# A change to a kernel

A Trainium2 kernel in raw Bass. Each change is traced through the code before it is run; then its result is given, and at the end why.

## The inputs

From the reference program:

~~~python
kernel_name = 'mk_xattn_ffn_d4_seqx_r4_2f8135'
~~~

The reference program's inputs, by name, type and shape:

~~~text
x: float32 [8, 112, 512]
ctx_2048: float32 [8, 375, 512]
mask_BxSx4224_bf0: bool [8, 112, 1056]
L0_xattn_wq: float32 [512, 512]
L0_xattn_wk: float32 [512, 512]
L0_xattn_wv: float32 [512, 512]
L0_xattn_wo: float32 [512, 512]
L0_ffn_w_gate: float32 [2048, 512]
L0_ffn_w_up: float32 [2048, 512]
L0_ffn_w_down: float32 [512, 2048]
L1_xattn_wq: float32 [512, 2048]
L1_xattn_wk: float32 [512, 512]
L1_xattn_wv: float32 [512, 512]
L1_xattn_wo: float32 [2048, 512]
L1_xattn_wk_ctx: float32 [512, 512]
L1_xattn_wv_ctx: float32 [512, 512]
L1_xattn_q_norm_w: float32 [128]
L1_xattn_k_norm_w: float32 [128]
L1_ffn_w_gate: float32 [2048, 512]
L1_ffn_w_up: float32 [2048, 512]
L1_ffn_w_down: float32 [512, 2048]
L2_xattn_Wq: float32 [512, 512]
L2_xattn_Wg: float32 [512, 512]
L2_xattn_bg: float32 [512]
L2_xattn_Wkv: float32 [1024, 512]
L2_xattn_Wo: float32 [512, 512]
L2_ffn_weight: float32 [512, 512]
L2_ffn_bias: float32 [512]
L3_xattn_wq: float32 [512, 512]
L3_xattn_bq: float32 [512]
L3_xattn_wkv: float32 [1024, 512]
L3_xattn_bkv: float32 [1024]
L3_xattn_wp: float32 [512, 512]
L3_xattn_bp: float32 [512]
L3_ffn_gate_cp: float32 [8134]
L3_ffn_up_cp: float32 [8134]
L3_ffn_down_cp: float32 [8134]
~~~

## The kernel

This version passes the check below. Parts that the changes do not touch are left out, as marked.

~~~python
from contextlib import ExitStack
import concourse.bass as bass
from concourse import mybir
F32 = mybir.dt.float32
BF16 = mybir.dt.bfloat16
ALU = mybir.AluOpType
ACT = mybir.ActivationFunctionType
AX = mybir.AxisListType.X
RADD = bass.bass_isa.ReduceOp.add
P = 128
NB, T, D = 8, 112, 512
S, SP, NS = 375, 125, 3
KT = D // P
SK = S + T
F = 2048
FT, FC = F // P, F // 512
HD, NH, NG = 128, 16, 4
HW = 32
# ... lines 19 to 26 left out
        self.sem_filled, self.sem_drained = filled, drained
        slot = {n: banks[j % len(banks)][0] for j, (n, _) in enumerate(order)}
        self.bank = {n: banks[j % len(banks)][1] for j, (n, _) in enumerate(order)}
        self.count, self.before, last = {}, {}, {}
# ... lines 31 to 35 left out
    def wait_filled(self, eng, b, n):
        eng.wait_ge(self.sem_filled, self.count[b, n])
    def wait_drained(self, eng, b, n):
        eng.wait_ge(self.sem_drained, self.count[b, n])
    def wait_free(self, eng, b, n):
        if self.before[b, n] is not None:
            eng.wait_ge(self.sem_drained, self.before[b, n])
class Chain:
    def __init__(self, sem):
        self.eng, self.sem, self.n = None, sem, 0
# ... lines 46 to 55 left out
    def get(self, n, /, rows=P, dt=F32, **dims):
        words = n if dt is F32 else (n + 1) // 2
        assert self.at + words <= self.region.shape[1], (self.at + words, self.region.shape)
        v = self.region[0:rows, self.at:self.at + words]
        self.at += words
        if dt is not F32:
            v = v.bitcast(dt)
        if dims:
            names = " ".join(dims)
            v = v.rearrange(f"p ({names}) -> p {names}", **dims)
        return v
# ... lines 67 to 69 left out
        ins = pe.transpose(dst, src, idn[0:k, 0:k])
    return ins
def product(pe, dst, pairs):
    for k, (lhs, rhs) in enumerate(pairs):
        ins = pe.matmul(dst, lhs, rhs, start=k == 0, stop=k == len(pairs) - 1)
    return ins
def build(nc, io, out, upto=8):
    with ExitStack() as ctx:
# ... lines 78 to 82 left out
        def sem(name):
            if name not in sems:
                sems[name] = ctx.enter_context(nc.semaphore(name))
            return sems[name]
        psum = ctx.enter_context(nc.psum_tensor("psum", [P, 8 * 512], F32))
        bank = [psum[:, i * 512:(i + 1) * 512] for i in range(8)]
# ... lines 89 to 109 left out
        tok = sm.get(64)
# ... lines 111 to 121 left out
        def rings(stage, a_banks, a_order, d_banks, d_order, o_banks=None, o_order=None, tiles=NB):
# ... lines 123 to 145 left out
        def ln_stats(dve, link, n, b, x=None):
# ... lines 147 to 150 left out
        def ln_power(pool, link, n, b, rows=T):
            k = NB * n + b
            pool.wait_ge(sem("variance"), k + 1)
            link(pool.tensor_scalar(rv[0:rows, k % 2, 0:1], mv[0:rows, k % 2, 1:2], 1.0, LN_EPS, ALU.mult, ALU.add))
            pool.tensor_tensor(rv[0:rows, k % 2, 1:2], rv[0:rows, k % 2, 0:1], neghalf[0:rows, 0:1],
                               ALU.pow).then_inc(sem("rstd"), 1)
# ... lines 157 to 196 left out
        def context_part():
# ... lines 198 to 207 left out
            kc, sq, kn, low, ex = (A.get(D, rows=SP) for _ in range(5))
# ... lines 209 to 213 left out
            ss, ssp, rk = tok[0:SP, 0:4], tok[0:SP, 4:8], tok[0:SP, 8:12]
# ... lines 215 to 260 left out
            def pe(pe):
                for b in range(NB):
                    pe.wait_ge(sem(f"context_ctxT{b % 2}"), 16 * (b // 2 + 1))
                    for name in steps:
# ... lines 265 to 287 left out
                        else:
# ... lines 289 to 292 left out
                            for c in range(2):
                                cols = slice((2 * j + c) * P, (2 * j + c + 1) * P)
# ... lines 295 to 406 left out
            def pool(pool):
# ... lines 408 to 411 left out
                for b in range(NB):
                    for s in range(NS):
                        pool.wait_ge(sem("context_squares"), NS * b + s + 1)
                        link(pool.tensor_scalar(ssp, ss, 1.0 / HD, 1e-6, ALU.mult, ALU.add))
                        pool.tensor_tensor(rk, ssp, neghalf[0:SP, :], ALU.pow).then_inc(sem("context_norms"), 1)
# ... lines 417 to 431 left out
        def weights_part():
# ... lines 433 to 443 left out
            def group(k):
                return (k % 2, k // 2, k // 2) if k < 32 else (2, k - 32, k - 16)
# ... lines 446 to 505 left out
            def act(act):
# ... lines 507 to 521 left out
                for k in range(NGROUP):
# ... lines 523 to 530 left out
                    if k == 32:
                        act.wait_ge(sem("weights_raw"), 16 * 3)
                        act.activation(w2below, w2raw, ACT.Abs, accum_out=wsum[:, 6, 0:1]).then_inc(sem("w2_abs"), 1)
# ... lines 534 to 539 left out
            def dve(dve):
                link = dve_chain.on(dve)
                for k in range(NGROUP):
# ... lines 543 to 547 left out
                    for j in range(4):
                        cols, t = slice(j * P, (j + 1) * P), 4 * g + j
# ... lines 550 to 552 left out
                    for j in range(4):
                        cols, t = slice(j * P, (j + 1) * P), 4 * g + j
# ... lines 555 to 599 left out
        def attention0(stage, n):
# ... lines 601 to 607 left out
            ctxV = A.get(2 * NS * D, rows=SP, s=2, n=NS, e=D)
            vnew = A.get(2 * D, rows=T, s=2, e=D)
            prob = A.get(SK, rows=T)
            probT = A.get(4 * T, i=4, t=T)
            o = A.get(D, rows=T)
            oT = A.get(KT * T, kt=KT, t=T)
            nmax, total, inv = tok[0:T, 0:1], tok[0:T, 2:4], tok[0:T, 4:5]
# ... lines 615 to 622 left out
            def sync(sp, batches):
                if 0 in batches:
                    x_ready(sp, n)
                for b in batches:
# ... lines 627 to 631 left out
                    sp.dma_start(ctxV[:, b % 2], io.ctx[b].rearrange("(n p) d -> p n d", p=SP)
                                 ).then_inc(sem(f"{stage}_ctxV{b % 2}"), 16)
            def pe(pe):
# ... lines 635 to 639 left out
                for b0, b1, b2 in iterations(3):
                    for w, g in ((wq, "q"), (wk, "k")):
                        if b1 is not None:
# ... lines 643 to 645 left out
                            for m in range(KT):
                                ins = product(pe, dst[:, m * T:(m + 1) * T],
                                              [(w[:, kt, m * P:(m + 1) * P], xnT[:, kt, :]) for kt in range(KT)])
                            ins.then_inc(act_ring.sem_filled, 1)
                    if b2 is not None:
# ... lines 651 to 653 left out
                        transposes(pe, [(dst[0:k, i * T:(i + 1) * T], prob[:, k0:k0 + k])
                                        for i, (k0, k) in enumerate(KEYS)], ident
                                   ).then_inc(dve_ring.sem_filled, 1)
                    if b1 is not None:
                        dve_ring.wait_free(pe, b1, "v")
                        product(pe, dve_ring.bank["v"][0:T, :], [(xnT[:, kt, :], wv[:, kt, :]) for kt in range(KT)]
                                ).then_inc(dve_ring.sem_filled, 1)
                    if b2 is not None:
# ... lines 662 to 665 left out
                        product(pe, dve_ring.bank["o"][0:T, :],
                                [(probT[0:k, i, :], ctxV[:, b2 % 2, i, :] if i < NS else vnew[:, b2 % 2, :])
# ... lines 668 to 673 left out
                    if b1 is not None:
# ... lines 675 to 678 left out
                        product(pe, dst[:, 0:S], [(qT[:, kt, :], ctxT[:, b1 % 2, kt, :]) for kt in range(KT)])
                        product(pe, dst[:, S:SK], [(qT[:, kt, :], kT[:, kt, :]) for kt in range(KT)]
                                ).then_inc(act_ring.sem_filled, 1)
                    if b2 is not None:
                        dve_ring.wait_drained(pe, b2, "o")
                        act_ring.wait_free(pe, b2, "oT")
                        transposes(pe, [(act_ring.bank["oT"][:, kt * T:(kt + 1) * T], o[:, kt * P:(kt + 1) * P])
                                        for kt in range(KT)], ident).then_inc(act_ring.sem_filled, 1)
                        act_ring.wait_drained(pe, b2, "oT")
                        dve_ring.wait_free(pe, b2, "y")
                        product(pe, dve_ring.bank["y"][0:T, :], [(oT[:, kt, :], wo[:, kt, :]) for kt in range(KT)]
                                ).then_inc(dve_ring.sem_filled, 1)
            def act(act):
                x_ready(act, n)
                def drain(b, g, dst):
                    act_ring.wait_filled(act, b, g)
                    act.copy(dst, act_ring.bank[g][:, 0:KT * T].rearrange("p (m t) -> p m t", m=KT)
                             ).then_inc(act_ring.sem_drained, 1)
                for b0, b1, b2 in iterations(3):
                    if b1 is not None:
                        drain(b1, "q", qT)
                        drain(b1, "k", kT)
                    if b0 is not None:
                        drain(b0, "xnT", xnT)
                    if b1 is not None:
                        act.wait_ge(sem(f"{stage}_max"), b1 + 1)
                        if b1 >= 2:
                            act.wait_ge(sem(f"{stage}_inverse"), b1 - 1)
                        act.activation(prob, act_ring.bank["s"][0:T, 0:SK], ACT.Exp, bias=nmax, scale=scale,
                                       accum_out=total[:, b1 % 2:b1 % 2 + 1]).then_inc(act_ring.sem_drained, 1)
                    if b2 is not None:
                        drain(b2, "oT", oT)
            def dve(dve):
# ... lines 712 to 714 left out
                for b0, b1, b2 in iterations(3):
                    if b2 is not None:
                        dve_ring.wait_filled(dve, b2, "pT")
                        src = dve_ring.bank["pT"]
                        dve.tensor_copy(probT[0:SP, 0:NS, :], src[0:SP, 0:NS * T].rearrange("p (i t) -> p i t", i=NS))
                        dve.tensor_copy(probT[0:T, NS, :], src[0:T, NS * T:4 * T]).then_inc(dve_ring.sem_drained, 1)
                    if b1 is not None:
                        dve_ring.wait_filled(dve, b1, "v")
                        dve.tensor_copy(vnew[:, b1 % 2, :], dve_ring.bank["v"][0:T, :]).then_inc(dve_ring.sem_drained, 1)
                    if b2 is not None:
                        act_ring.wait_drained(dve, b2, "s")
                        dve.reciprocal(inv, total[:, b2 % 2:b2 % 2 + 1]).then_inc(sem(f"{stage}_inverse"), 1)
                        dve.wait_ge(sem(f"{stage}_inverse"), b2 + 1)
                        dve_ring.wait_filled(dve, b2, "o")
                        dve.tensor_scalar(o, dve_ring.bank["o"][0:T, :], inv, None, ALU.mult
# ... lines 730 to 742 left out
            def pool(pool):
                x_ready(pool, n)
                link = pool_chain.on(pool)
                for b in range(NB):
                    ln_power(pool, link, n, b)
            return dict(load=load_weights, sync=sync, pe=pe, act=act, dve=dve, pool=pool)
        def ternary_ffn(stage, n, m0, qb, silu, hadamard):
# ... lines 750 to 767 left out
            amax, cx, rx = tok[0:T, 0:2], tok[0:T, 2:6], tok[0:T, 6:7]
            half, ch, chr_, hmax = tok[0:T, 7:9], tok[0:T, 9:12], tok[0:T, 12:13], tok[0:T, 13:17]
            hm, rh, ysc = tok[0:T, 17:18], tok[0:T, 18:19], tok[0:T, 20:22]
# ... lines 771 to 792 left out
            def pe(pe):
                x_ready(pe, n)
                pe.wait_ge(sem(f"{stage}_weights"), 16 * (3 + H))
                for bs in iterations(3 + H):
                    b0, b1, b2, b3 = bs[0], bs[1], bs[2], bs[2 + H]
                    for c in range(FC):
                        if b1 is not None:
                            act_ring.wait_drained(pe, b1, "xiT")
                            for w, ring, g in ((wg, act_ring, f"g{c}"), (wu, dve_ring, f"u{c}")):
                                ring.wait_free(pe, b1, g)
                                product(pe, ring.bank[g][0:T, :],
# ... lines 804 to 813 left out
                    if hadamard:
                        for c in range(FC):
                            if b2 is not None:
                                act_ring.wait_drained(pe, b2, f"h{c}")
                                act_ring.wait_free(pe, b2, f"w{c}")
                                for j in range(4):
                                    ins = product(pe, act_ring.bank[f"w{c}"][0:T, j * P:(j + 1) * P],
# ... lines 821 to 831 left out
                    if b3 is not None:
                        act_ring.wait_drained(pe, b3, f"hi{FC - 1}")
                        dve_ring.wait_free(pe, b3, "y")
                        product(pe, dve_ring.bank["y"][0:T, :], [(hiT[:, ft, :], wd[:, ft, :]) for ft in range(FT)]
# ... lines 836 to 876 left out
            def dve(dve):
# ... lines 878 to 880 left out
                def quantize_x(b):
# ... lines 882 to 885 left out
                    link(dve.reciprocal(rx, cx[:, s:s + 1]))
                    link(dve.tensor_scalar(half[:, s:s + 1], cx[:, s:s + 1], ws[0:T, m0:m0 + 1], 0.5, ALU.mult, ALU.mult))
                    c3 = ch[:, b % 3:b % 3 + 1]
                    if silu:
                        link(dve.scalar_tensor_tensor(chr_, cx[:, s:s + 1], half[:, s:s + 1],
                                                      ws[0:T, m0 + 1:m0 + 2], ALU.mult, ALU.mult))
                        dve.tensor_scalar(c3, chr_, float(F) ** -0.5, None, ALU.mult
# ... lines 893 to 900 left out
                def quantize_h(b, src):
# ... lines 902 to 905 left out
                    link(dve.reciprocal(rh, hm))
# ... lines 907 to 957 left out
            def pool(pool):
                x_ready(pool, n)
                link = pool_chain.on(pool)
                for b in range(NB):
                    ln_power(pool, link, n, b)
            return dict(load=load, sync=lambda sp: None, pe=pe, act=act, dve=dve, pool=pool)
        def attention1(stage, n):
            R = Area(R1)
            wq = R.get(WF, kt=KT, f=F)
            kT = R.get(NG * S, g=NG, k=S)
            kTn = R.get(2 * NG * T, s=2, g=NG, t=T)
# ... lines 969 to 975 left out
            raw = A.get(D, rows=T)
            sq = A.get(D, rows=T)
            r1, r2 = A.get(2 * D, rows=T, s=2, e=D), A.get(D, rows=T)
            qT = A.get(2 * 4 * T, s=2, h=4, t=T)
            ctxV = A.get(NS * D, rows=SP, n=NS, e=D)
# ... lines 981 to 987 stand in the diff
            ss, ssp = tok[0:T, 0:4], tok[0:T, 4:8]
            rk = tok[0:T, 8:12]
# ... lines 990 to 997 stand in the diff
                k = 4 * g + h + ahead
                return i - 1 + k // NH, k % NH
            def live(item):
                return 0 <= item[0] < NB
            slots = [(g, h) for g in range(NG) for h in range(4)]
            turn = {}
            act_order, act_banks, dve_order, dve_banks, rotations = [], [], [], [], []
            for g, h in slots:
                def fill(order, banks, name, b, place):
                    order.append((name, -b))
                    banks.append(place)
                if h == 0:
                    b, j = group(0, g, 1)
                    fill(act_order, act_banks, f"qT{j}", b, 3)
                b, j = head(0, g, h, 0)
                fill(act_order, act_banks, f"s{j}", b, j % 2)
                b, j = head(0, g, h, -2)
                fill(dve_order, dve_banks, f"pT{j}", b, 4 + j % 2)
                if h == 0:
                    b, j = group(0, g, 2)
                    fill(act_order, act_banks, f"q{j}", b, 2)
                    rotations.append((f"q{j}", -b))
                if h == 2:
                    if g == 1:
                        fill(act_order, act_banks, "xnT", 0, 3)
                    if g == 2:
                        fill(act_order, act_banks, "kn", 0, 2)
                        rotations.append(("kn", 0))
# ... lines 1026 to 1037 stand in the diff
                        turn[i - lag, name] = len(turn)
            act_ring, dve_ring = rings(stage, act_banks, act_order, dve_banks, dve_order)
            updates.append(dve_ring)
            def load_early(sp):
                updates[0].wait_drained(sp, NB - 1, "y")
# ... lines 1043 to 1049 left out
            def sync(sp, load_next):
# ... lines 1051 to 1053 left out
                sp.dma_start(cq, io.qnw.to_broadcast([T, P])).then_inc(sem(f"{stage}_tables"), 16)
                sp.dma_start(ck, io.knw_row.to_broadcast([T, P])).then_inc(sem(f"{stage}_tables"), 16)
                for b in range(NB):
                    if b == 2:
                        load_next(sp)
                    for g in range(NG):
                        cols, k = slice(g * HD, (g + 1) * HD), NG * b + g
                        if b:
                            act_ring.wait_filled(sp, b - 1, f"s{4 * g + 3}")
# ... lines 1063 to 1069 stand in the diff
            def context_at(b, g):
                return 16 * (NG * b + g + 1) if b else 16 * NG
            def pe(pe):
                x_ready(pe, n)
                pe.wait_ge(sem(f"{stage}_weights"), 160)
                def project(b, name, w):
                    act_ring.wait_drained(pe, b, "xnT")
                    act_ring.wait_free(pe, b, name)
                    product(pe, act_ring.bank[name][0:T, :], [(xnT[:, kt, :], w[:, kt, :]) for kt in range(KT)]
                            ).then_inc(act_ring.sem_filled, 1)
                def turned(b, name, src):
                    act_ring.wait_free(pe, b, name)
                    transposes(pe, [(act_ring.bank[name][:, h * T:(h + 1) * T], src[:, h * P:(h + 1) * P])
                                    for h in range(4)], ident).then_inc(act_ring.sem_filled, 1)
                def half_of_y(b, g, a):
                    y = dve_ring.bank["y"][0:T, :]
                    if a == 0:
                        act_ring.wait_drained(pe, b, f"oT{g}")
                        if g == 0:
                            dve_ring.wait_free(pe, b, "y")
                    for h in (2 * a, 2 * a + 1):
                        ins = pe.matmul(y, oT[:, g % 2, h, :], wo[:, 4 * g + h, :], start=4 * g + h == 0,
                                        stop=4 * g + h == NH - 1)
                    if (g, a) == (NG - 1, 1):
                        ins.then_inc(dve_ring.sem_filled, 1)
                for i in range(NB + 2):
                    for g, h in slots:
                        b, j = group(i, g, 1)
                        if h == 0 and live((b, j)):
                            k = turn[b, f"q{j}"]
                            pe.wait_ge(sem(f"{stage}_rotated"), k + 1)
                            turned(b, f"qT{j}", r1[:, k % 2, :])
                        b, j = head(i, g, h, 0)
                        if live((b, j)):
# ... lines 1104 to 1106 left out
                                act_ring.wait_drained(pe, b, f"qT{g}")
                            act_ring.wait_free(pe, b, f"s{j}")
                            dst, q = act_ring.bank[f"s{j}"][0:T, :], qT[:, g % 2, h, :]
                            product(pe, dst[:, 0:S], [(q, kT[:, g, :])])
                            product(pe, dst[:, S:SK], [(q, kTn[:, b % 2, g, :]), (identb[0:T, 0:T], later)]
# ... lines 1112 to 1118 stand in the diff
                                       ident).then_inc(dve_ring.sem_filled, 1)
                        b, j = group(i, g, 2)
                        if h == 0 and live((b, j)):
                            project(b, f"q{j}", wq[:, :, j * 512:(j + 1) * 512])
                        if h == 2 and live((i, 0)):
                            if g == 1:
                                pe.wait_ge(sem(f"{stage}_xn"), i + 1)
                                turned(i, "xnT", xn)
                            if g == 2:
                                project(i, "kn", wk)
                            if g == 3:
                                k = turn[i, "kn"]
                                pe.wait_ge(sem(f"{stage}_rotated"), k + 1)
                                turned(i, "kT", r1[:, k % 2, :])
                                project(i, "vn", wv)
# ... lines 1134 to 1156 stand in the diff
                    act_ring.wait_filled(act, b, name)
                    act.copy(dst, act_ring.bank[name][:, 0:4 * T].rearrange("p (h t) -> p h t", h=4)
                             ).then_inc(act_ring.sem_drained, 1)
                def squares(b, name):
                    act_ring.wait_filled(act, b, name)
                    if turn[b, name]:
                        act.wait_ge(sem(f"{stage}_rotated"), turn[b, name])
                    act.copy(raw, act_ring.bank[name][0:T, :])
# ... lines 1165 to 1170 stand in the diff
                        b, j = head(i, g, h, 0)
                        if live((b, j)):
                            k = NH * b + j
                            act_ring.wait_filled(act, b, f"s{j}")
# ... lines 1175 to 1181 stand in the diff
                        if h == 2 and live((i, 0)):
                            if g == 1:
                                drain(i, "xnT", xnT)
                            if g == 2:
                                squares(i, "kn")
                            if g == 3:
# ... lines 1188 to 1196 stand in the diff
                dve.wait_ge(sem(f"{stage}_tables"), 80)
                link(dve.tensor_copy(later, r1[:, 0, 0:T]))
                for c, s in ((cq, sq_), (ck, sk)):
                    link(dve.tensor_copy(tmp, c))
                    dve.scalar_tensor_tensor(s[:, 0:64], tmp[:, 64:128], -1.0, sin, ALU.mult, ALU.mult)
# ... lines 1202 to 1204 left out
                def four(v, a=0, z=P):
                    return v.rearrange("p (h e) -> p h e", h=4)[:, :, a:z]
                def spread(v, a=0, z=P):
                    return v[:, a:z].unsqueeze(1).to_broadcast([T, 4, z - a])
                def rotate_first(b, name, s):
                    act_ring.wait_drained(dve, b, name)
                    dve.tensor_reduce(ss, four(sq), AX, ALU.add).then_inc(sem(f"{stage}_squares"), 1)
                    dve.tensor_tensor(four(r2, 0, 64), four(raw, 64, P), spread(s, 0, 64), ALU.mult)
                    link(dve.tensor_tensor(four(r2, 64, P), four(raw, 0, 64), spread(s, 64, P), ALU.mult))
                def rotate_second(b, name, c):
                    k = turn[b, name]
                    r = r1[:, k % 2, :]
                    if k >= 2:
                        was, old = next(key for key, v in turn.items() if v == k - 2)
                        act_ring.wait_filled(dve, was, dict(kn="kT").get(old, f"qT{old[1:]}"))
                    link(dve.tensor_tensor(four(r), four(raw), spread(c), ALU.mult))
                    if name == "kn":
                        link(dve.tensor_tensor(r, r, r2, ALU.add))
                        dve.wait_ge(sem(f"{stage}_norms"), k + 1)
                        dve.tensor_tensor(four(r), four(r), rk.unsqueeze(2).to_broadcast([T, 4, P]), ALU.mult
                                          ).then_inc(sem(f"{stage}_rotated"), 1)
                    else:
                        dve.wait_ge(sem(f"{stage}_norms"), k + 1)
# ... lines 1228 to 1244 stand in the diff
                            act_ring.wait_filled(dve, b, f"s{j}")
                            link(dve.tensor_reduce(mx[:, k:k + 1], act_ring.bank[f"s{j}"][0:T, 0:SK], AX, ALU.max,
                                                   negate=True))
                            dve.tensor_tensor(nmax[:, k:k + 1], mx[:, k:k + 1], rq[:, (NG * b + g) % 3, h:h + 1],
                                              ALU.mult).then_inc(sem(f"{stage}_max"), 1)
                        b, j = head(i, g, h, -2)
                        if live((b, j)):
                            dve_ring.wait_filled(dve, b, f"pT{j}")
                            src = dve_ring.bank[f"pT{j}"]
                            dve.tensor_copy(probT[0:SP, j % 2, 0:NS, :],
                                            src[0:SP, 0:NS * T].rearrange("p (i t) -> p i t", i=NS))
                            dve.tensor_copy(probT[0:T, j % 2, NS, :], src[0:T, NS * T:4 * T]
                                            ).then_inc(dve_ring.sem_drained, 1)
                        if (g, h) == (1, 3) and live((i - 2, 0)):
                            add_to_x(dve, dve_ring, i - 2)
                        if live((i, 0)):
# ... lines 1261 to 1266 left out
                            if (g, h) == (2, 3):
                                rotate_first(i, "kn", sk)
                            if (g, h) == (3, 0):
                                rotate_second(i, "kn", ck)
                        b, j = group(i, g, 2)
                        if live((b, j)):
# ... lines 1273 to 1276 left out
            def pool(pool):
                x_ready(pool, n)
                link = pool_chain.on(pool)
                def norms(k, dst, factor):
                    pool.wait_ge(sem(f"{stage}_squares"), k + 1)
# ... lines 1282 to 1295 stand in the diff
            wq, wg, wo = (W.get(KT * D, kt=KT, e=D) for _ in range(3))
            A = Area(WK)
            xn = A.get(D, rows=T)
            xnT = A.get(KT * T, kt=KT, t=T)
            low, ex = A.get(D, rows=T), A.get(D, rows=T)
# ... lines 1301 to 1307 left out
            oT = A.get(KT * T, kt=KT, t=T)
            z = tok[0:T, 0:16].rearrange("p (c h) -> p c h", c=KT)
            act_ring, dve_ring = rings(
                stage, range(4), [("fqT", 2), ("oT", 3), ("xnT", 0)],
# ... lines 1312 to 1316 left out
            def sync(sp):
                x_ready(sp, n)
                sp.dma_start(bg, io.bg2.to_broadcast([T, D])).then_inc(sem(f"{stage}_bias"), 16)
# ... lines 1320 to 1324 left out
            def pe(pe):
                x_ready(pe, n)
                pe.wait_ge(sem(f"{stage}_weights"), 48)
                for b0, b1, b2, b3 in iterations(4):
                    if b1 is not None:
                        act_ring.wait_drained(pe, b1, "xnT")
                        dve_ring.wait_free(pe, b1, "q")
                        product(pe, dve_ring.bank["q"][0:T, :], [(xnT[:, kt, :], wq[:, kt, :]) for kt in range(KT)]
# ... lines 1333 to 1338 left out
                    if b1 is not None:
                        dve_ring.wait_free(pe, b1, "g")
                        product(pe, dve_ring.bank["g"][0:T, :], [(xnT[:, kt, :], wg[:, kt, :]) for kt in range(KT)]
                                ).then_inc(dve_ring.sem_filled, 1)
                    if b2 is not None:
                        act_ring.wait_drained(pe, b2, "fqT")
                        pe.wait_ge(sem(f"{stage}_kv{b2 % 2}"), 16 * (b2 // 2 + 1))
                        for a in range(2):
                            dve_ring.wait_free(pe, b2, f"a{a}")
                            for c in range(2):
                                ins = product(pe, dve_ring.bank[f"a{a}"][0:T, c * 132:(c + 1) * 132],
                                              [(fqT[:, 2 * a + c, :], kv[:, b2 % 2, 2 * a + c, :])])
                            ins.then_inc(dve_ring.sem_filled, 1)
                    if b3 is not None:
                        pe.wait_ge(sem(f"{stage}_o"), b3 + 1)
                        act_ring.wait_free(pe, b3, "oT")
                        transposes(pe, [(act_ring.bank["oT"][:, kt * T:(kt + 1) * T], o[:, kt * P:(kt + 1) * P])
# ... lines 1356 to 1361 left out
                    if b3 is not None:
                        act_ring.wait_drained(pe, b3, "oT")
                        dve_ring.wait_free(pe, b3, "y")
                        product(pe, dve_ring.bank["y"][0:T, :], [(oT[:, kt, :], wo[:, kt, :]) for kt in range(KT)]
                                ).then_inc(dve_ring.sem_filled, 1)
            def act(act):
                x_ready(act, n)
                def drain(b, g, dst):
                    act_ring.wait_filled(act, b, g)
                    act.copy(dst, act_ring.bank[g][:, 0:KT * T].rearrange("p (m t) -> p m t", m=KT)
                             ).then_inc(act_ring.sem_drained, 1)
                for b0, b1, b2, b3 in iterations(4):
# ... lines 1374 to 1376 left out
                    if b2 is not None:
                        drain(b2, "fqT", fqT)
# ... lines 1379 to 1383 left out
                    if b3 is not None:
                        drain(b3, "oT", oT)
                    if b0 is not None:
                        drain(b0, "xnT", xnT)
            def dve(dve):
# ... lines 1389 to 1392 left out
                for b0, b1, b2, b3 in iterations(4):
# ... lines 1394 to 1413 left out
                    if b2 is not None:
                        for a in range(2):
# ... lines 1416 to 1419 left out
                            link(dve.reciprocal(za, za))
                            if a == 0:
                                if b2:
                                    act_ring.wait_filled(dve, b2 - 1, "oT")
                            for c in range(2):
                                ins = dve.tensor_tensor(
                                    o[:, (2 * a + c) * P:(2 * a + c + 1) * P].rearrange("p (h e) -> p h e", h=4),
                                    both[:, c, 0:P].rearrange("p (h e) -> p h e", h=4),
                                    za[:, c, :].unsqueeze(2).to_broadcast([T, 4, HW]), ALU.mult)
# ... lines 1429 to 1435 left out
            def pool(pool):
                x_ready(pool, n)
                link = pool_chain.on(pool)
                for b in range(NB):
                    ln_power(pool, link, n, b)
            return dict(load=load, sync=sync, pe=pe, act=act, dve=dve, pool=pool)
        def ternary_layer(stage, n):
# ... lines 1443 to 1452 left out
            def sync(sp):
                x_ready(sp, n)
                sp.dma_start(bias, io.bias2.to_broadcast([T, D])).then_inc(sem(f"{stage}_bias"), 16)
            def pe(pe):
                x_ready(pe, n)
                pe.wait_ge(sem(f"{stage}_weights"), 16)
                for b0, b1 in iterations(2):
# ... lines 1460 to 1464 left out
                    if b1 is not None:
                        act_ring.wait_drained(pe, b1, "xnT")
                        dve_ring.wait_free(pe, b1, "y")
                        product(pe, dve_ring.bank["y"][0:T, :], [(xnT[:, b1 % 2, kt, :], w[:, kt, :]) for kt in range(KT)]
# ... lines 1469 to 1492 left out
            def pool(pool):
                x_ready(pool, n)
                link = pool_chain.on(pool)
                for b in range(NB):
                    ln_power(pool, link, n, b)
            return dict(load=load, sync=sync, pe=pe, act=act, dve=dve, pool=pool)
        def attention3(stage, n):
# ... lines 1500 to 1503 left out
            qm = Area(R1, 2 * NS * D).get(2 * NH * T, s=2, c=KT, j=4, t=T)
# ... lines 1505 to 1510 left out
            prob = A.get(6 * S, rows=T, s=3, j=2, k=S)
            probT = A.get(4 * NS * T, rows=SP, s=2, j=2, i=NS, t=T)
            oT = A.get(KT * T, c=KT, t=T)
# ... lines 1514 to 1517 left out
            scale = float(HW) ** -0.5
            nmax = tok[0:T, 0:6].rearrange("p (s j) -> p s j", s=3)
            mx = tok[0:T, 6:10].rearrange("p (s j) -> p s j", s=2)
            total = tok[0:T, 10:26], tok[0:T, 26:42]
            inv = tok[0:T, 42:58]
            am, rr = tok[0:T, 58:59], tok[0:T, 59:60]
            cx, co = tok[0:T, 60:62], tok[0:T, 62:64]
            NPAIR = NH // 2
# ... lines 1526 to 1543 left out
            s_ring, even_ring = rings(stage, range(4), [(f"s{h}", 1) for h in range(NH)], (4,), even_order)
# ... lines 1545 to 1550 left out
            def sync(sp, load_next):
                x_ready(sp, n)
                sp.dma_start(bq, io.bq3.to_broadcast([T, D])).then_inc(sem(f"{stage}_bias"), 16)
                sp.dma_start(bp, io.bp3.to_broadcast([T, D])).then_inc(sem(f"{stage}_bias"), 16)
                for b in range(NB):
                    if b >= 2:
                        s_ring.wait_filled(sp, b - 2, f"s{NH - 1}")
# ... lines 1558 to 1565 left out
            def pe(pe):
                x_ready(pe, n)
                pe.wait_ge(sem(f"{stage}_weights"), 64)
                for i in range(NB + 2):
                    for kind, j, lag in steps:
# ... lines 1571 to 1573 left out
                        if kind == "q":
                            odd_ring.wait_drained(pe, b, "xiT")
                            out_ring.wait_free(pe, b, "q")
                            product(pe, out_ring.bank["q"][0:T, :], [(xiT[:, kt, :], wq[:, kt, :]) for kt in range(KT)]
# ... lines 1578 to 1590 left out
                        elif kind == "s":
# ... lines 1592 to 1594 left out
                            for h in (2 * j, 2 * j + 1):
                                s_ring.wait_free(pe, b, f"s{h}")
                                product(pe, s_ring.bank[f"s{h}"][0:T, 0:S],
                                        [(qm[:, b % 2, h // 4, h % 4, :], kT[:, b % 2, h // 4, :])]
                                        ).then_inc(s_ring.sem_filled, 1)
                        elif kind == "pT":
                            for a, ring in enumerate((even_ring, odd_ring)):
# ... lines 1602 to 1604 left out
                                transposes(pe, [(ring.bank[f"pT{h}"][0:SP, t * T:(t + 1) * T],
                                                 prob[:, (NPAIR * b + j) % 3, a, t * SP:(t + 1) * SP])
                                                for t in range(NS)], ident).then_inc(ring.sem_filled, 1)
                        elif kind == "o":
# ... lines 1609 to 1613 left out
                            for t in range(NS):
                                for a in range(2):
                                    h = 2 * j + a
                                    ins = pe.matmul(o_ring.bank["o"][h % 4 * HW:(h % 4 + 1) * HW,
                                                                     h // 4 * T:(h // 4 + 1) * T],
                                                    V[b % 2][:, t, h * HW:(h + 1) * HW], probT[:, j % 2, a, t, :],
# ... lines 1620 to 1622 left out
                        elif kind == "ot":
                            o_ring.wait_drained(pe, b, "o")
                            out_ring.wait_free(pe, b, "ot")
                            transposes(pe, [(out_ring.bank["ot"][0:T, c * P:(c + 1) * P], oT[:, c, :])
                                            for c in range(KT)], ident).then_inc(out_ring.sem_filled, 1)
                        elif kind == "y":
                            odd_ring.wait_drained(pe, b, "oiT")
                            out_ring.wait_free(pe, b, "y")
                            product(pe, out_ring.bank["y"][0:T, :], [(oiT[:, kt, :], wp[:, kt, :]) for kt in range(KT)]
                                    ).then_inc(out_ring.sem_filled, 1)
            def act(act):
                x_ready(act, n)
                for i in range(NB + 2):
                    for kind, j, lag in steps:
# ... lines 1637 to 1639 left out
                        if kind == "s":
                            k = (NPAIR * b + j) % 3
                            act.wait_ge(sem(f"{stage}_max"), NPAIR * b + j + 1)
                            if j == 0 and b >= 2:
                                act.wait_ge(sem(f"{stage}_inverse"), b - 1)
                            for a in range(2):
                                h = 2 * j + a
                                s_ring.wait_filled(act, b, f"s{h}")
                                act.activation(prob[:, k, a, :], s_ring.bank[f"s{h}"][0:T, 0:S], ACT.Exp,
                                               bias=nmax[:, k, a:a + 1], scale=scale, accum_out=total[b % 2][:, h:h + 1]
                                               ).then_inc(s_ring.sem_drained, 1)
                        elif kind == "pT":
                            h = 2 * j + 1
                            odd_ring.wait_filled(act, b, f"pT{h}")
                            act.copy(probT[:, j % 2, 1], odd_ring.bank[f"pT{h}"][0:SP, 0:NS * T]
# ... lines 1655 to 1669 left out
            def dve(dve):
# ... lines 1671 to 1679 left out
                for i in range(NB + 2):
                    for kind, j, lag in steps:
# ... lines 1682 to 1701 left out
                        elif kind == "ot":
                            s_ring.wait_drained(dve, b, f"s{NH - 1}")
                            dve.reciprocal(inv, total[b % 2]).then_inc(sem(f"{stage}_inverse"), 1)
                            dve.wait_ge(sem(f"{stage}_inverse"), b + 1)
# ... lines 1706 to 1735 left out
        def spline_ffn(stage, n):
# ... lines 1737 to 1800 left out
            def act(act):
                x_ready(act, n)
                def drain(b, g, dst):
                    act_ring.wait_filled(act, b, g)
                    act.copy(dst, act_ring.bank[g][:, :].rearrange("p (j t) -> p j t", j=4)
                             ).then_inc(act_ring.sem_drained, 1)
                for b0, b1, b2 in iterations(3, NT):
                    for c in range(FC):
# ... lines 1809 to 1817 left out
                        if b2 is not None:
                            drain(b2, f"h{c}", hT[:, 4 * c:4 * c + 4, :])
                    if b0 is not None:
                        drain(b0, "xnT", xnT)
# ... lines 1822 to 1927 left out
    zero, one = np.zeros(5), np.eye(5)
# ... lines 1929 to 1949 left out
def kernel(**inputs):
# ... lines 1951 to 1970 left out
    head = np.arange(P) // HW
# ... lines 1972 to 2002 left out
~~~

## The check

Each version is built for the chip and then run in the instruction-level simulator with its race detector on. The run must end, and the outputs must be finite and agree with the reference within bounds. A version can fail by a data race, a semaphore race, a deadlock, NaN or inf, wrong values, a read of memory that it has not written, or a refusal by the build. The simulator fills memory that was never written with NaN and refuses most reads of bytes that still belong to an earlier tile.

## Change 1, to the kernel above

~~~diff
--- before.py
+++ after.py
@@ -981,7 +981,6 @@
             vnew = A.get(2 * D, rows=T, s=2, e=D)
             prob = A.get(3 * SK, rows=T, s=3, k=SK)
             probT = A.get(2 * 4 * T, s=2, i=4, t=T)
-            o = A.get(D, rows=T)
             oT = A.get(2 * 4 * T, s=2, h=4, t=T)
             cos, sin, tmp = sq[:, 0:64], sq[:, 64:P], r2[:, 0:P]
             cq, sq_, ck, sk = (A.get(P, rows=T) for _ in range(4))
@@ -990,8 +989,7 @@
             rq = tok[0:T, 12:24].rearrange("p (s h) -> p s h", s=3)
             nmax = tok[0:T, 24:27]
             mx = tok[0:T, 27:30]
-            total = tok[0:T, 32:40].rearrange("p (s h) -> p s h", s=2)
-            inv = tok[0:T, 40:44]
+            total = tok[0:T, 32:35]
             def group(i, g, ahead):
                 return i - 1 + (g + ahead) // NG, (g + ahead) % NG
             def head(i, g, h, ahead):
@@ -1026,12 +1024,10 @@
                     if g == 3:
                         fill(act_order, act_banks, "kT", 0, 3)
                         fill(act_order, act_banks, "vn", 0, 2)
-                    fill(dve_order, dve_banks, f"o{group(0, g, -1)[1]}", group(0, g, -1)[0], 6)
+                    fill(act_order, act_banks, f"oT{group(0, g, -1)[1]}", group(0, g, -1)[0], 6)
                 if h == 3:
                     if g == 1:
                         fill(dve_order, dve_banks, "y", -2, 7)
-                    b, j = group(0, g, -1)
-                    fill(act_order, act_banks, f"oT{j}", b, 3)
             for i in range(NB + 2):
                 for name, lag in rotations:
                     if 0 <= i - lag < NB:
@@ -1063,7 +1059,7 @@
                             sp.wait_ge(sem(f"{stage}_ctxK"), 16 * k)
                         sp.dma_start(kT[:, g, :], d_k1[:, b, g * S:(g + 1) * S]).then_inc(sem(f"{stage}_ctxK"), 16)
                         if b:
-                            dve_ring.wait_filled(sp, b - 1, f"o{g}")
+                            act_ring.wait_filled(sp, b - 1, f"oT{g}")
                             sp.wait_ge(sem(f"{stage}_ctxV"), 16 * k)
                         sp.dma_start(ctxV[:, :, cols], d_v1[:, b].rearrange("p (n e) -> p n e", n=NS)[:, :, cols]
                                      ).then_inc(sem(f"{stage}_ctxV"), 16)
@@ -1112,7 +1108,7 @@
                                     ).then_inc(act_ring.sem_filled, 1)
                         b, j = head(i, g, h, -2)
                         if live((b, j)):
-                            act_ring.wait_drained(pe, b, f"s{j}")
+                            pe.wait_ge(sem(f"{stage}_scaled"), NH * b + j + 1)
                             dve_ring.wait_free(pe, b, f"pT{j}")
                             transposes(pe, [(dve_ring.bank[f"pT{j}"][0:k, t * T:(t + 1) * T],
                                              prob[:, (NH * b + j) % 3, k0:k0 + k]) for t, (k0, k) in enumerate(KEYS)],
@@ -1134,23 +1130,19 @@
                         b, j = group(i, g, -2)
                         if h % 2 and live((b, j)):
                             half_of_y(b, j, h // 2)
-                        b, j = group(i, g, -1)
-                        if h == 3 and live((b, j)):
-                            dve_ring.wait_drained(pe, b, f"o{j}")
-                            turned(b, f"oT{j}", o)
                         b, j = head(i, g, h, -3)
                         if live((b, j)):
                             m, cols = j // 4, slice(j // 4 * HD, (j // 4 + 1) * HD)
                             if j % 4 == 0:
                                 pe.wait_ge(sem(f"{stage}_ctxV"), context_at(b, m))
                                 act_ring.wait_drained(pe, b, "vn")
-                                dve_ring.wait_free(pe, b, f"o{m}")
+                                act_ring.wait_free(pe, b, f"oT{m}")
                             dve_ring.wait_drained(pe, b, f"pT{j}")
-                            ins = product(pe, dve_ring.bank[f"o{m}"][0:T, (j % 4) * HD:(j % 4 + 1) * HD],
-                                          [(probT[0:k, j % 2, t, :], ctxV[:, t, cols] if t < NS else vnew[:, b % 2, cols])
+                            ins = product(pe, act_ring.bank[f"oT{m}"][:, (j % 4) * T:(j % 4 + 1) * T],
+                                          [(ctxV[:, t, cols] if t < NS else vnew[:, b % 2, cols], probT[0:k, j % 2, t, :])
                                            for t, (k0, k) in enumerate(KEYS)])
                             if j % 4 == 3:
-                                ins.then_inc(dve_ring.sem_filled, 1)
+                                ins.then_inc(act_ring.sem_filled, 1)
             def act(act):
                 x_ready(act, n)
                 def drain(b, name, dst):
@@ -1165,6 +1157,9 @@
                     act.activation(sq, act_ring.bank[name][0:T, :], ACT.Square).then_inc(act_ring.sem_drained, 1)
                 for i in range(NB + 2):
                     for g, h in slots:
+                        b, j = group(i, g, -1)
+                        if h == 3 and live((b, j)):
+                            drain(b, f"oT{j}", oT[:, j % 2])
                         b, j = group(i, g, 1)
                         if h == 0 and live((b, j)):
                             drain(b, f"qT{j}", qT[:, j % 2])
@@ -1175,7 +1170,7 @@
                             act.wait_ge(sem(f"{stage}_max"), k + 1)
                             act.activation(prob[:, k % 3, :], act_ring.bank[f"s{j}"][0:T, 0:SK], ACT.Exp,
                                            bias=nmax[:, k % 3:k % 3 + 1], scale=rq[:, (NG * b + g) % 3, h:h + 1],
-                                           accum_out=total[:, g % 2, h:h + 1]).then_inc(act_ring.sem_drained, 1)
+                                           accum_out=total[:, k % 3:k % 3 + 1]).then_inc(act_ring.sem_drained, 1)
                         b, j = group(i, g, 2)
                         if h == 0 and live((b, j)):
                             squares(b, f"q{j}")
@@ -1188,9 +1183,6 @@
                                 drain(i, "kT", kTn[:, i % 2])
                                 act_ring.wait_filled(act, i, "vn")
                                 act.copy(vnew[:, i % 2, :], act_ring.bank["vn"][0:T, :]).then_inc(act_ring.sem_drained, 1)
-                        b, j = group(i, g, -1)
-                        if h == 3 and live((b, j)):
-                            drain(b, f"oT{j}", oT[:, j % 2])
             def dve(dve):
                 x_ready(dve, n)
                 link = dve_chain.on(dve)
@@ -1228,17 +1220,6 @@
                         dve.tensor_tensor(r, r, r2, ALU.add).then_inc(sem(f"{stage}_rotated"), 1)
                 for i in range(NB + 2):
                     for g, h in slots:
-                        b, j = group(i, g, -1)
-                        if h == 3 and live((b, j)):
-                            act_ring.wait_drained(dve, b, f"s{4 * j + 3}")
-                            link(dve.reciprocal(inv, total[:, j % 2, :]))
-                            dve_ring.wait_filled(dve, b, f"o{j}")
-                            if NG * b + j:
-                                k = NG * b + j - 1
-                                act_ring.wait_filled(dve, k // NG, f"oT{k % NG}")
-                            dve.tensor_tensor(four(o), dve_ring.bank[f"o{j}"][0:T, :].rearrange("p (h e) -> p h e", h=4),
-                                              inv.unsqueeze(2).to_broadcast([T, 4, P]), ALU.mult
-                                              ).then_inc(dve_ring.sem_drained, 1)
                         b, j = head(i, g, h, 0)
                         if live((b, j)):
                             k = (NH * b + j) % 3
@@ -1282,14 +1263,20 @@
                     link(pool.tensor_scalar(ssp, ss, 1.0 / HD / factor ** 2, 1e-6 / factor ** 2, ALU.mult, ALU.add))
                     pool.tensor_tensor(dst, ssp, neghalf[0:T, 0:4], ALU.pow).then_inc(sem(f"{stage}_norms"), 1)
                 for i in range(NB + 2):
-                    for g in range(NG):
+                    for g, h in slots:
                         b, j = group(i, g, 2)
+                        if h == 1 and live((b, j)):
+                            norms(turn[b, f"q{j}"], rq[:, (NG * b + j) % 3, :], float(HD) ** -0.5)
+                        if (g, h) == (0, 3) and live((i, 0)):
+                            ln_power(pool, link, n, i)
+                        if (g, h) == (2, 3) and live((i, 0)):
+                            norms(turn[i, "kn"], rk, 1.0)
+                        b, j = head(i, g, h, 0)
                         if live((b, j)):
-                            norms(turn[b, f"q{j}"], rq[:, (NG * b + j) % 3, :], float(HD) ** -0.5)
-                        if g == 0 and live((i, 0)):
-                            ln_power(pool, link, n, i)
-                        if g == 2 and live((i, 0)):
-                            norms(turn[i, "kn"], rk, 1.0)
+                            k = NH * b + j
+                            act_ring.wait_drained(pool, b, f"s{j}")
+                            pool.tensor_scalar(prob[:, k % 3, :], prob[:, k % 3, :], total[:, k % 3:k % 3 + 1], None,
+                                               ALU.divide).then_inc(sem(f"{stage}_scaled"), 1)
             return dict(load=load_early, sync=sync, pe=pe, act=act, dve=dve, pool=pool)
         def attention2(stage, n):
             W = Area(R1)
~~~

### Trace

1. The hunks in order.
   - `o` (D words of A) goes, and later A buffers move down 512 words. `total` becomes `tok[0:T, 32:35]`, and `inv` goes.
   - `oT{j}` leaves bank 3 and is listed at h == 2 in bank 6 of the act ring. `o{j}` leaves the dve ring.
   - Sync waits for `oT{g}` filled before reloading ctxV.
   - PE's `pT` waits on the new semaphore `scaled`.
   - PE loses `turned(oT)`, and the value product swaps operands to write `[:, 112*(j%4)...]` of `oT{m}`.
   - ACT drains `oT` at the top of h == 3, and its Exp sums into `total[k % 3]`.
   - DVE loses the reciprocal and the multiply into `o`.
   - Pool walks slots, runs norms at h == 1, ln at (0,3), kn at (2,3), and divides `prob` in place.

2. Shapes of the new product. lhsT is `ctxV[:, t, cols]` [125, 128] or `vnew[:, b % 2, cols]` [112, 128]. rhs is `probT[0:k, j % 2, t, :]` [k, 112]. The result is [128, 112], at columns 0, 112, 224, 336 up to 448 of 512, in one bank. Each of the four groups opens with start. Does the next start destroy the previous head? The Trainium skill's page on PSUM says that `first_mm` clears bits over the bank and not data. The earlier head's group is complete by then, so its numbers stay. The drain reads `[:, 0:4*T]` as (h t), all 128 rows written. `half_of_y` takes `oT[:, g%2, h, :]` with the head dim on partitions, as `wo[:, 4g+h, :]` needs.

3. Act ring order. For `head(i,g,h,-3)`, k = 4g+h-3. At (g,2) k = 4g-1, so the group g-1 finishes there and increments filled. At g = 0 that is j = 15 of batch i-2, which agrees with `group(0,0,-1)` = (-2, 3), lag 2. Slot (1,2) fills s6, xnT, oT0. Slot (2,2) fills s10, kn, oT1. Slot (3,2) fills s14, kT, vn, oT2. In the PE text the product stands after those blocks, and the list appends oT after them. ACT drains the h == 2 items, then oT at the top of h == 3, then s{4g+3}. Both counters follow the list; the order agrees.

4. Dve ring order. At (1,3) the list has pT then y. PE fills pT, then y through `half_of_y` with group(i,1,-2) = 3 and a = 1. DVE drains pT, then `add_to_x`. Nothing else remains in that ring, so the counts hold.

5. Bank 6 reuse. At (g,3) j%4 == 0 starts group g in bank 6, while oT{g-1} was filled at (g,2). `act_ring.wait_free(pe, b, f"oT{m}")` waits for that drain. ACT makes it before needing anything from slot (g,3), so PE is not waiting on itself. The other three heads write after that wait. For oT0 of batch 0 there is no predecessor, and x_ready stands before it, as it does for every other bank at a stage start.

6. Is the SBUF `oT[:, j % 2]` overwritten early? ACT writes group g-1 at (g,3) after the fill at (g,2). The last reader of group g-3 is `half_of_y` at (g-1,3), earlier on PE. The Trainium skill's TensorE page says matmuls complete in program order, so the fill's increment covers it.

7. `prob` and `total`, three slots, head k = 3 against k = 0. ACT waits `s3` filled. PE issues s3 in the slot after the one holding pT of head 0 (s at slot 2), and pT0 waited for `scaled` >= 1. Thus the pool's divide of head 0 and the transposes that read it are done before ACT writes slot 0. The divide is also the only reader of `total[0]`, and it carries the increment. At k = 127 the same chain runs through head 124, and scaled ends at 128. Pool waits for s drained, so both `prob` and the accumulated sum are written before it reads.

8. `nmax[k%3]` lost a direct PE wait on s drained. DVE waits s_k filled, which implies PE passed `scaled` for k-3, and pool had passed s drained for k-3. The Exp that read nmax is therefore over. `rq[(G+2)%3]` replaces group G-1: norms waits for squares, which DVE raises after q is drained. ACT drains q at (g,0) after the Exp of (g,0), past all of group G-1.

9. Can pool's new order lock up? PE at slot k needs scaled of k-2.
   - At (g,1) pool holds head (g,1) until squares of q. It has scaled (g,0), so PE can go through (g,2). The q fill is at (g,0) and its squares drain at (g,0). The DVE slot of q's `rotate_first` is in left-out lines; only h == 3 or later would lock.
   - Is that placement plausible? ACT at (2,2) waits in `squares(i, "kn")` for the q rotation before it, then drains oT1 at (2,3), which PE's product at (2,3) needs. A rotation of q starting at h == 3 would sit close to the next `qT` at (g+1,0); the printed lines do not show one.
   - kn: DVE `rotate_first` is at (2,3), where its pT is head (2,1), already scaled. Pool then gives norms before scaling (2,3). `rotate_second` at (3,0) needs pT of (2,2), scaled. This closes.
   - ln_power at (0,3) holds head (0,3). DVE needs that one only at (1,1), while PE wants xn at (1,2). The statistics' slot is left out, but any slot through (1,0) works.
   - Rotation order q, q, q, kn, q matches `rotations`, so the norms counts agree.

10. Which waits went with the removed DVE block? It waited s drained for `inv`, `o{j}` filled for the multiply, and oT filled for `o`; both buffers are gone, and `o{j}` has left the dve ring. `probT[j%2]`: DVE writes head k after pT_k at slot k+2, and PE's product of k-2 is at slot k+1. It is closed by the pT filled wait. PE also waits pT drained before its product.

11. ctxV: the last reader of columns g for batch b-1 is the product that increments `oT{g}` filled, so the sync wait covers it. `vnew[:, i%2]` is rewritten at (3,2), after batch i-2 ended at (0,2).

12. Legality. The Pool operands are `prob` and `total`, both fp32 in SBUF, so no PSUM is touched. The scalar is [T,1]. The skill does not say whether Pool takes divide; pool already runs `pow` here. Each core works on its own partitions. `tok` 32:35 overlaps neither mx 27:30 nor the 64-word end. Softmax sums are positive, and dividing before V is the same mathematics.

13. Weighing: the riskiest access is the pool's in-place divide against ACT's reuse of slot k%3, closed by `pe.wait_ge(sem(f"{stage}_scaled"), NH * b + j + 1)` ahead of the later s fill. A small doubt stays on the left-out DVE slots and on divide. The forecast is a pass.

Verdict before the run: it passes the check (chance of passing: 84 in 100).

### Result

The version was refused by the build.

~~~text
AssertionError: tensor_scalar on nc.gpsimd: op0=divide and op1=bypass must each be one of bypass, add, subtract, mult, max, min, is_equal, is_gt, is_ge, is_le, is_lt, the Pool engine's TENSOR_SCALAR op set (neuron-cc: NCC_IXCG966 "Instruction engine check failed (Pool)"; a bit-vector op pair is a Vector-engine-only form there, NCC_IBIR766). not_equal and the bit-vector ops run on nc.vector.tensor_scalar; divide, pow, mod and abs_max on neither engine's tensor_scalar
  line 1987, in kernel: build(nc, io, out)
  line 1897, in build: @block.gpsimd
  line 1902, in _: st["pool"](pool)
  line 1278, in pool: pool.tensor_scalar(prob[:, k % 3, :], prob[:, k % 3, :], total[:, k % 3:k % 3 + 1], None,
~~~

## Trying a fix

The build refuses `pool.tensor_scalar` at line 1278: `op0=divide` with `op1=bypass`. It lists the allowed Pool ops, among them mult, and says that divide and pow belong to neither engine's `tensor_scalar`. Change 1 set this off by normalising `prob` with `ALU.divide`. Step 12 argued from the kernel's use of pow, but the printed pow calls, in `ln_power` and `norms`, are `tensor_tensor`, a different instruction. No other printed `tensor_scalar` uses divide. A repair that keeps the division by the row's sum on Pool must do it without that op. The sums are positive, so `tensor_tensor` with pow and `neghalf` gives total^-0.5, and multiplying by it twice gives prob/total. The small result can replace `total[k % 3]`, and `link` must order it before the product. Moving the work to another engine would change the planned split.

~~~diff
--- before.py
+++ after.py
@@ -1276,6 +1276,8 @@
                             k = NH * b + j
                             act_ring.wait_drained(pool, b, f"s{j}")
-                            pool.tensor_scalar(prob[:, k % 3, :], prob[:, k % 3, :], total[:, k % 3:k % 3 + 1], None,
-                                               ALU.divide).then_inc(sem(f"{stage}_scaled"), 1)
+                            root = total[:, k % 3:k % 3 + 1]
+                            link(pool.tensor_tensor(root, root, neghalf[0:T, 0:1], ALU.pow))
+                            pool.tensor_scalar(prob[:, k % 3, :], prob[:, k % 3, :], root, root,
+                                               ALU.mult, ALU.mult).then_inc(sem(f"{stage}_scaled"), 1)
             return dict(load=load_early, sync=sync, pe=pe, act=act, dve=dve, pool=pool)
         def attention2(stage, n):
~~~

Both multiplications are in the listed set, and pow appears in the form the kernel already runs on Pool. The new write to `total[k % 3]` follows the Exp through `wait_drained`, and the next Exp on that slot comes after `scaled` and a later s fill. `scaled` still rises once per head. The risks are two pointer scalars on Pool, and a fault in the new slot order hidden by the refusal, likely only in left-out DVE lines. A pass is expected. Chance of passing: 80 in 100.

The patched version passed the check.

The run confirms that pow in a `tensor_tensor` and two multiplications by a pointer scalar are accepted on Pool and agree with the reference within bounds; it was not run on a chip. The patch cures the fault for the check. Pool still scales `prob` in place, at the cost of one small linked instruction per head and of the plain sum in `total`. The printed `pow` calls are three: besides `ln_power` and `norms` there is one in the Pool function of `context_part`, also a `tensor_tensor`. The body of `link` and some DVE slots are in left-out lines, so that the patch orders its two instructions and that the new slot order does not lock rest on the run; it showed no race and no deadlock.

## Why change 1 failed

The deciding rule is the build's: an ALU operation is allowed per engine and per instruction, so the same operation can be accepted in one Pool instruction and refused in another. The message gives the set for `tensor_scalar`; that Pool takes `pow` in a `tensor_tensor` is shown by the kernel that passes. Before the change no printed line used `ALU.divide`: DVE took `dve.reciprocal(inv, total[:, j % 2, :])` and multiplied into `o`. No semaphore or slot order plays a part in the refusal.

On a chip. The build refuses this version, so no program exists and nothing reaches a chip.

The trace in hindsight. Step 12 is where it went wrong. It raised the question whether Pool takes divide and then leaned on "pool already runs `pow` here". Step 13 kept divide only as a small doubt.

The precedent was of another instruction. In the printed Pool code, `pow` appears only in `pool.tensor_tensor`, with `neghalf` as the second tensor; the `tensor_scalar` beside it uses `ALU.mult, ALU.add`. Matching engine, instruction and operation together would have left divide without any support. In the printed lines of `attention0` and `attention3`, the softmax sums are inverted with `dve.reciprocal`, and no printed line of the kernel before the change divides by them.

The order in step 7 holds where its lines are printed: pT of head 0 is in slot 2, before s3 in slot 3, and `scaled` ends at 128. The columns in step 2 end at 448 of 512. None of this could decide a case that is refused before anything runs. The patched version passed with the new slot order unchanged.

To carry over. When a change gives an engine's instruction a new ALU operation, check that operation against that engine and that instruction; Pool running `pow` in a `tensor_tensor` supports nothing about its `tensor_scalar`, and by the message the Vector engine's `tensor_scalar` does not take `divide` either.
